# Masked cross-attention, top-2 expert routing, second cross-attention and nested-width self-attention

A Trainium2 kernel in raw Bass, and a series of changes to it. Each change is traced through the code, then its result is given.

The kernel runs four layers over 1024 tokens in two batches: cross-attention A, a mixture-of-experts layer B with shared and routed experts, cross-attention C, and self-attention D. The tensor engine takes PSUM banks from the four-bank ring `wk` in the fixed order of `JOBS`; each job signals `job_mm`, and the vector or scalar engine that empties the bank signals `job_dve` or `job_act`. The four banks of `ts` carry score rounds, hidden products and the slot-to-token product, guarded by `s_exp`, `hid_act` and other counts. For routing, the vector engine builds one-hot expert choices and slot numbers, and a one-hot product turns them into row indices; GpSimd then gathers token rows from `xs_d` and scatters expert outputs to `y_d`. Large SBUF buffers such as `pr[0]` and `pr[1]` are reused between layers, and explicit semaphore waits order the handovers.

## The inputs

The reference program's inputs, by name, type and shape:

~~~text
x: float32 [2, 512, 128]
ctx_1024: float32 [2, 77, 128]
mask_Bx1xSxS2_ik1: int32 [2, 1, 512, 77]
g_xattn: float32 [2]
g_ffn: float32 [2]
L0_xattn_Wq: float32 [128, 128]
L0_xattn_bq: float32 [128]
L0_xattn_Wk: float32 [128, 128]
L0_xattn_bk: float32 [128]
L0_xattn_Wv: float32 [128, 128]
L0_xattn_bv: float32 [128]
L0_xattn_Wo: float32 [128, 128]
L0_xattn_bo: float32 [128]
L0_ffn_router_w: float32 [128, 8]
L0_ffn_w1: float32 [8, 128, 512]
L0_ffn_b1: float32 [8, 512]
L0_ffn_w2: float32 [8, 512, 128]
L0_ffn_b2: float32 [8, 128]
L0_ffn_sw1: float32 [128, 512]
L0_ffn_sb1: float32 [512]
L0_ffn_sw2: float32 [512, 128]
L0_ffn_sb2: float32 [128]
L1_xattn_Wv: float32 [128, 128]
L1_xattn_Wk: float32 [128, 128]
L1_xattn_Wq: float32 [128, 128]
L1_xattn_Wo: float32 [128, 128]
L1_xattn_bo: float32 [128]
L1_ffn_router_prob: float32 [4, 256, 4]
L1_ffn_norm_w: float32 [128]
L1_ffn_norm_b: float32 [128]
L1_ffn_q_w: float32 [128, 128]
L1_ffn_q_b: float32 [128]
L1_ffn_k_w: float32 [128, 128]
L1_ffn_k_b: float32 [128]
L1_ffn_v_w: float32 [128, 128]
L1_ffn_v_b: float32 [128]
L1_ffn_o_w: float32 [128, 128]
L1_ffn_o_b: float32 [128]
~~~

## The kernel

This version passes the check below. Parts that the changes do not touch are left out, as marked.

~~~python
from contextlib import ExitStack
import numpy as np
import concourse.bass as bass
from concourse import mybir
F32 = mybir.dt.float32
BF16 = mybir.dt.bfloat16
I32 = mybir.dt.int32
U16 = mybir.dt.uint16
F16 = mybir.dt.float16
ALU = mybir.AluOpType
ACT = mybir.ActivationFunctionType
AX = mybir.AxisListType
P = 128
B = 2
S = 512
D = 128
NT = B * S // P
TB = S // P
H = 16
DH = D // H
NK = 77
E = 8
F = 512
FC = F // P
CAP = 320
SLOTS = E * CAP
ST = SLOTS // P
NTOK = B * S
ROWS = 2 * NTOK
H2 = 8
DH2 = D // H2
EPS = 1e-5
SHARED_SCALE = 0.1
BIG = 0x7180
ONE = 0x3F80
NONE = 4096.0
FEPS = float(np.finfo(np.float32).eps)
MASKED_ROWS = NK + 3 * H
HEADS_OF = [H2 >> e for e in range(TB)]
NQ = [P * sum(h < n for n in HEADS_OF) for h in range(H2)]
QM2 = [(e, h) for e in range(TB) for h in range(HEADS_OF[e])]
D_BANKS = [[(0, 0)], [(1, 0), (5, 384)], [(2, 0), (6, 256)], [(3, 0), (7, 256)]]
D_WIDTH = 1792
P2AT = {0: 0, 1: 512, 5: 896, 2: 1024, 6: 1280, 3: 1408, 7: 1664}
P2H4 = TB * D_WIDTH
O_AT = [[(0, 0)], [(1, 0), (4, 3 * P)], [(2, 0), (5, 2 * P), (6, 3 * P)], [(3, 0), (7, 2 * P)]]
COLS = ["bqA", "bkA", "bqD", "bkD", "nw", "nb", "zero"] + [f"hm{i}" for i in range(4)] + ["hd0", "hd1"] + \
    [f"sb1_{c}" for c in range(FC)] + [f"b1_{k}" for k in range(E * FC)]
COL = {name: i for i, name in enumerate(COLS)}
NCOL = len(COLS)
PACK = [("ident", P), ("cols", NCOL), ("wkA", P), ("ctxT", B * NK),
# ... lines 52 to 59 left out
NPACK = _at
PACK_CUT = [0, PACK_AT["wqA"][0], PACK_AT["woA"][0], NPACK]
BPACK = [("ones", P), ("identb", P), ("big4", 4 * NK), ("selA", H * NK), ("selC", 4 * NK), ("selD", 2 * P), ("tri", P),
# ... lines 63 to 67 left out
NBPACK = _at
BPACK_CUT = [0, BPACK_AT["selA"][0], NBPACK]
IN_TILES = [range(5 * (e // 2), 5 * (e // 2) + 3) if e % 2 == 0 else range(5 * (e // 2) + 3, 5 * (e // 2) + 5) for e in range(E)]
OUT_TILES = [range(5 * (e // 2), 5 * (e // 2) + 2) if e % 2 == 0 else range(5 * (e // 2) + 2, 5 * (e // 2) + 5) for e in range(E)]
AHEAD = 12
OB = 8
UNITS = [("A", 0), ("A", 1), ("C", 0), ("C", 1), ("D", 0), ("D", 1)]
UNIT = {u: i for i, u in enumerate(UNITS)}
LN = {(L, b): 2 * i + b for i, L in enumerate("ABCD") for b in range(B)}
WKB = 4
WARM_X = {("A", 0): 6, ("A", 1): 0, ("B", 0): 0, ("B", 1): 6, ("C", 0): 66, ("C", 1): 0, ("D", 0): 2, ("D", 1): 0}
def bank_jobs():
    jobs = []
    def add(who, *names):
        jobs.extend((name, who) for name in names)
    def mx(L, b, lo, hi):
        add("dve", *[("mx", L, b, n) for n in range(lo, hi)])
    def mx4(L):
        for t in (0, 2):
            add("dve", *[("mx4", L, t, i) for i in range(4)])
# ... lines 88 to 98 left out
    def wk_round(L, b):
        add("act", *[("s", L, b, j) for j in range(4)])
# ... lines 101 to 161 left out
JOBS = bank_jobs()
JOB = {name: n for n, (name, _) in enumerate(JOBS)}
WK_ROUNDS = {("A", 1): 1, ("C", 1): 2, ("D", 0): 1, ("D", 1): 1}
assert all(JOB["s", L, b, 0] % 2 == 0 for L, b in WK_ROUNDS)
def taken(n):
    who = JOBS[n][1]
    return who, sum(1 for _, w in JOBS[:n + 1] if w == who)
def build(nc, a, out):
    with ExitStack() as ctx:
        def sb(name, shape, dt=F32):
            return ctx.enter_context(nc.sbuf_tensor(name, shape, dt))
        def sem(name):
            return ctx.enter_context(nc.semaphore(name))
        def dram(name, shape, dt):
            return nc.dram_tensor(name, shape, dt, kind="Internal").ap()
        ts = ctx.enter_context(nc.psum_tensor("ts", [P, 4, 512], F32))
        wk = ctx.enter_context(nc.psum_tensor("wk", [P, WKB, 512], F32))
# ... lines 179 to 229 left out
        he = pr[0][:, FC * NTOK:FC * NTOK + 3 * FC * CAP].rearrange("p (r c n) -> p r c n", r=3, c=FC)
        xg = pr[1][:, 0:ST * D].rearrange("p (i d) -> p i d", d=D)
        xgT = pr[1][:, ST * D:ST * D + SLOTS]
        ostage = [onT[i // TB][:, D * (i % TB):D * (i % TB) + D] for i in range(OB)]
        prs = [pr[i][:, :].rearrange("p (r j n) -> p r j n", r=4, j=4) for i in range(2)]
        def pack(name):
            lo, hi = PACK_AT[name]
            return pk[:, lo:hi]
        def bpack(name):
            lo, hi = BPACK_AT[name]
            return bpk[:, lo:hi].bitcast(BF16)
        def col(name):
            at = PACK_AT["cols"][0] + COL[name]
            return pk[:, at:at + 1]
# ... lines 244 to 248 left out
        iota8 = pack("iota8").rearrange("p (t e) -> p t e", e=E)
        iota = bpack("iota")
        at, to = BPACK_AT["token"]
        token = bpk[:, at:to].bitcast(F16).rearrange("p (c t) -> p c t", c=2)
        hot_at = pr[0][:, FC * NTOK:FC * NTOK + NT * P].bitcast(F16).rearrange("p (c t n) -> p c t n", c=2, t=NT)
        tile_at, hot_tok = (pr[0][:, FC * NTOK + NT * (P + i * ST):FC * NTOK + NT * (P + i * ST + ST)].bitcast(F16).rearrange(
            "p (c t i) -> p c t i", c=2, t=NT) for i in range(2))
        gate_s = sb("gate_s", [P, 6, NT * E])
        lg, gates, gates2, cand = (gate_s[:, i, :].rearrange("p (t e) -> p t e", e=E) for i in range(4))
        rt = gate_s[:, 4:6, :].rearrange("p c (t e) -> p c t e", e=E)
        best = sb("best", [P, NT])
        sums = sb("sums", [P, NT])
        first = sb("first", [P, 2, NT])
        hotb = sb("hotb", [P, 2, NT, E], BF16)
        n1 = sb("n1", [P, E])
        g12 = sb("g12", [P, 2, NT])
        p12 = sb("p12", [P, 2, NT])
        s12 = sb("s12", [P, 2, NT])
        at_f = sb("at_f", [P, 2, NT])
        den = sb("den", [P, NT])
        slot_i = sb("slot_i", [P, 2, NT], I32)
        at_i = sb("at_i", [P, 2, 2, NT], I32)
        src_i = sb("src_i", [P, ST], I32)
        unused = sb("unused", [P, ST])
        dst_i = sb("dst_i", [P, ST], I32)
        xs_d = dram("xs_d", [ROWS, D], F32)
        y_d = dram("y_d", [ROWS, D], F32)
        x_in = [sem(f"x_in{b}") for b in range(B)]
        mask_in, maskn_in, vrow_in = sem("mask_in"), sem("maskn_in"), sem("vrow_in")
        pk_in = [sem(f"pk_in{i}") for i in range(3)]
        bpk_in = [sem(f"bpk_in{i}") for i in range(2)]
        moe_in = [sem(f"moe_in{i}") for i in range(3)]
        warm_ready, shift_ready = sem("warm_ready"), sem("shift_ready")
        mx4_mm, mx4_out = sem("mx4_mm"), sem("mx4_out")
        half_ready, vst_zero, nsp_zero, xTD_zero = sem("half_ready"), sem("vst_zero"), sem("nsp_zero"), sem("xTD_zero")
        vst2_zero = sem("vst2_zero")
        dve = sem("dve_chain")
        pol = sem("pool_chain")
        hb_ready, tg_ready, tgs_ready, bias_ready = sem("hb_ready"), sem("tg_ready"), sem("tgs_ready"), sem("bias_ready")
        mneg_ready, mnegn_ready = sem("mneg_ready"), sem("mnegn_ready")
        var_ready, rstd_ready, xn_ready, xb_ready = sem("var_ready"), sem("rstd_ready"), sem("xn_ready"), sem("xb_ready")
        job_mm, job_dve, job_act = sem("job_mm"), sem("job_dve"), sem("job_act")
        nsp_ready = sem("nsp_ready")
        s_mm, s_exp = sem("s_mm"), sem("s_exp")
        pv1_mm = sem("pv1_mm")
        x_moe = sem("x_moe")
        ex_ready, hot_ready, at_ready, dst_ready = (sem(n) for n in ("ex_ready", "hot_ready", "at_ready", "dst_ready"))
        slot_ready = sem("slot_ready")
        hid_mm, hid_act = sem("hid_mm"), sem("hid_act")
        fill_src, fill_y, xs_out = (sem(n) for n in ("fill_src", "fill_y", "xs_out"))
        rows_mm, rows_ready = sem("rows_mm"), sem("rows_ready")
        xg_in = [sem(f"xg_in{e}") for e in range(E)]
        y_in = [sem(f"y_in{b}") for b in range(B)]
        y_scats = [sem(f"y_scat{i}") for i in range(OB)]
        out_sem = sem("out_sem")
        def done(*name):
            who, value = taken(JOB[name])
            return (job_dve if who == "dve" else job_act), value
        TS_ROUNDS = [(L, b, r) for L, b in UNITS for r in range(4) if WK_ROUNDS.get((L, b)) != r]
        def s_index(L, b, r):
            return TS_ROUNDS.index((L, b, r))
        def exps_done(L, b, r):
            if WK_ROUNDS.get((L, b)) == r:
                return done("s", L, b, 3)
            return s_exp, 2 * (s_index(L, b, r) + 1)
        block = ctx.enter_context(nc.Block())
        @block.sync
        def _(sp):
            def load_pack(i):
                sl = slice(PACK_CUT[i], PACK_CUT[i + 1])
                sp.dma_start(pk[:, sl], a["pk"][:, sl]).then_inc(pk_in[i], 16)
            def load_bpack(i):
                sl = slice(BPACK_CUT[i], BPACK_CUT[i + 1])
                sp.dma_start(bpk[:, sl], a["bpk"][:, sl]).then_inc(bpk_in[i], 16)
# ... lines 323 to 337 left out
            sp.dma_start(y_d[:, :].rearrange("(c t p) d -> p (c t) d", p=P, t=NT),
                         fill[:, :].unsqueeze(1).broadcast_to([P, 2 * NT, D])).then_inc(fill_y, 16)
            xs_v = xs_d[:, :].rearrange("(c t p) d -> p c t d", p=P, t=NT)
            for b in range(B):
# ... lines 342 to 345 left out
            for i in range(OB):
                sp.wait_ge(y_scats[i], 16 * len(range(i, ST, OB)))
            for b in range(B):
                for c in range(2):
                    t = slice(TB * b, TB * b + TB)
                    sp.dma_start(y12[:, c, t, :], y_v[:, c, t, :]).then_inc(y_in[b], 16)
            for b in range(B):
                sp.wait_ge(*done("y", "D", b))
                sp.dma_start(out[:, TB * b:TB * b + TB, :], xb[:, TB * b:TB * b + TB, :]).then_inc(out_sem, 16)
            sp.wait_ge(out_sem, 32)
        @block.gpsimd
        def _(pool):
            n_own = [0]
            def own(ins):
                n_own[0] += 1
                ins.then_inc(pol, 1)
                pool.wait_ge(pol, n_own[0])
            def zero_values(L):
                own(pool.memset(vst[L][:, :, :, :, :], 0.0))
                for m in range(2):
                    pool.memset(vst[L][:, :, m, :, 16 * m + DH:16 * m + DH + 1], 1.0).then_inc(vst_zero, 1)
            def pow_rstd(L, b):
                n = 2 if L == "D" else 1
                pool.wait_ge(var_ready, LN[L, b] + 1)
                pool.tensor_tensor(rstd[:, b, 0:n, :], ve[:, b, 0:n, :],
                                   half[:, 0:n * TB].rearrange("p (n t) -> p n t", n=n), ALU.pow).then_inc(rstd_ready, 1)
            def shift_rstd(L, b):
                own(pool.tensor_scalar(shift[:, :], mv[:, b, :, 0], -1.0, None, ALU.mult))
                pool.wait_ge(rstd_ready, LN[L, b] + 1)
                pool.tensor_tensor(shift[:, :], shift[:, :], rstd[:, b, 0, :], ALU.mult).then_inc(shift_ready, 1)
# ... lines 376 to 378 left out
            pool.wait_ge(maskn_in, 16)
            pool.tensor_scalar(nspA[:, :, 0:NK], maskn, 0.0, -1.0, ALU.is_equal, ALU.mult).then_inc(mnegn_ready, 1)
            pow_rstd("A", 1)
            shift_rstd("A", 1)
# ... lines 383 to 390 left out
            BIAS = {"boA": (0, tg[:, 0:1]), "sb2": (1, tgs[:, 0:1]), "boC": (2, tg[:, 1:2]), "obD": (3, tg[:, 3:4])}
            for name, (i, gate) in BIAS.items():
                pool.tensor_scalar(bias[:, i, :], pack(name), gate, None, ALU.mult).then_inc(bias_ready, 1)
            pool.wait_ge(bias_ready, 4)
            def x_bias(L, b, i, x_ready, value):
                pool.wait_ge(x_ready, value)
                t = slice(TB * b, TB * b + TB)
                pool.tensor_tensor(xb[:, t, :], x[:, t, :], bias[:, i, :].unsqueeze(1).broadcast_to([P, TB, D]),
                                   ALU.add).then_inc(xb_ready, 1)
            for b in range(B):
                x_bias("A", b, 0, x_in[b], 16)
            pow_rstd("B", 0)
            shift_rstd("B", 0)
            for b in range(B):
                x_bias("B", b, 1, *done("y", "A", b))
            pow_rstd("B", 1)
            def gather(i):
                e = next(e for e in range(E) if i in IN_TILES[e])
                pool.indirect_dma_start(xg[:, i, :], None, xs_d, bass.IndirectOffsetOnAxis(ap=src_i[:, i:i + 1], axis=0),
                                        bounds_check=ROWS - 1, oob_is_err=False).then_inc(xg_in[e], 16)
            def scatter(i):
                pool.wait_ge(*done("eo", i))
                pool.indirect_dma_start(y_d, bass.IndirectOffsetOnAxis(ap=dst_i[:, i:i + 1], axis=0),
                                        ostage[i % OB], None, bounds_check=ROWS - 1, oob_is_err=False).then_inc(y_scats[i % OB], 16)
            pool.wait_ge(xs_out, 16 * 2 * B)
            pool.wait_ge(rows_ready, 1)
            for i in range(AHEAD):
                gather(i)
            pool.wait_ge(dst_ready, 1)
            pool.wait_ge(fill_y, 16)
            for i in range(ST):
                scatter(i)
                if AHEAD + i < ST:
                    gather(AHEAD + i)
            for b in range(B):
                pow_rstd("C", b)
            shift_rstd("C", 1)
            pool.wait_ge(nsp_ready, UNIT["C", 0] + 1)
            for b in range(B):
                x_bias("C", b, 2, x_moe, b + 1)
            pool.wait_ge(job_mm, JOB["eo", ST - 1] + 1)
            own(pool.memset(vst2, 0.0))
            pool.memset(vst2[:, :, :, :, DH2:DH2 + 1], 1.0).then_inc(vst2_zero, 1)
            for b in range(B):
                pow_rstd("D", b)
                pool.wait_ge(rstd_ready, LN["D", b] + 1)
                own(pool.tensor_scalar(rtg[:, b, :], rstd[:, b, 0, :], tg[:, 3:4], None, ALU.mult))
                for t in range(TB):
                    m = pool.tensor_scalar(xb[:, TB * b + t, :], x[:, TB * b + t, :], mv[:, b, t, 0:1], rtg[:, b, t:t + 1],
# ... lines 440 to 447 left out
        def _(pe):
            seen = [0]
            def bank(*name):
                n = JOB[name]
                assert n == seen[0], (name, JOBS[seen[0]])
                seen[0] += 1
                if n >= WKB:
                    who, value = taken(n - WKB)
                    if who != "pe":
                        pe.wait_ge(job_dve if who == "dve" else job_act, value)
                return wk[:, n % WKB, :]
            def keep_warm(w, n):
                for _ in range(n):
                    m = pe.matmul(w, warm[:, 0:P], warm[:, :], start=True, stop=True)
                return m if n else None
            def fill(L, b, n):
                keep_warm(bank("fill", L, b), n).then_inc(job_mm, 1)
            def after(*name):
                pe.wait_ge(*done(*name))
            def columns(L, b):
                return xTD[:, b, :] if L == "D" else xT[:, S * b:S * b + S]
            def transposes_x(L, b):
                w = bank("xT", L, b)
                keep_warm(w, WARM_X[L, b])
                for t in range(TB):
                    pe.wait_ge(xn_ready, TB * LN[L, b] + t + 1)
                    m = pe.transpose(w[:, P * t:P * t + P], xn[:, TB * b + t, :], ident)
                m.then_inc(job_mm, 1)
            def project(name, L, b, wait_products=0):
                w = bank(name, L, b)
                keep_warm(w, wait_products)
                after("xT", L, b)
                if name == "v":
# ... lines 481 to 485 left out
            def context_keys(L):
                w = bank("k", L)
                pe.matmul(w[:, 0:B * NK], pack(f"wk{L}"), ctxT, start=True, stop=True).then_inc(job_mm, 1)
            def context_values(L):
                w = bank("v", L)
                for b in range(B):
                    m = pe.matmul(w[0:NK, P * b:P * b + P], ctxT[:, NK * b:NK * b + NK], pack(f"wv{L}"),
                                  start=True, stop=(L == "C"))
                    if L == "A":
                        m = pe.matmul(w[0:NK, P * b:P * b + P], vrow[0:1, P:P + NK], vrow[0:1, 0:P], start=False, stop=True)
                m.then_inc(job_mm, 1)
            def any_kept(b):
                w = bank("some", b)
                pe.wait_ge(mneg_ready, b + 1)
                pe.matmul(w, onesb[0:NK, :], mnegT[:, S * b:S * b + S], start=True, stop=True).then_inc(job_mm, 1)
            def maxima4(L, t):
                if t % 2 == 0:
                    first = JOB["mx4", L, t, 0]
                    banks = {(first + i) % WKB: bank("mx4", L, t, i) for i in range(4)}
                else:
                    banks = {j: ts[:, j, :] for j in range(4)}
                    if t == 3:
                        pe.wait_ge(mx4_out, 1 if L == "A" else 3)
                    elif L == "C":
                        pe.wait_ge(hid_act, 2 * FC + FC * E)
                if t == 0:
                    if L == "C":
                        keep_warm(banks[0], 3)
                    after("q", L, 0)
                    after("k", L)
                if L == "A":
                    for j in range(4):
                        pe.matmul(banks[j][:, 0:4 * NK], mnegT[:, P * t:P * t + P], bpack("big4")[0:NK, :],
                                  start=True, stop=False, skip_group_check=True)
                for j in range(4):
                    m = pe.matmul(banks[j][:, 0:4 * NK], qT[0][32 * j:32 * j + 32, P * t:P * t + P],
                                  kblk[L][32 * j:32 * j + 32, 0, :, :].rearrange("p i k -> p (i k)"),
                                  start=(L == "C"), stop=True, skip_group_check=True)
                if t % 2 == 0:
                    m.then_inc(job_mm, 4)
                else:
                    m.then_inc(mx4_mm, 1)
            def maxima(L, b, lo, hi):
                if lo == 0:
                    after("q", L, b)
                    after(*(("k", "D", b) if L == "D" else ("k", L)))
                pairs = [range(n, min(n + 2, hi)) for n in range(lo, hi, 2)]
                for pair in pairs:
                    banks = {}
                    for n in pair:
                        banks[n] = bank("mx", L, b, n)
                        if L == "A":
                            t = n // 4
                            pe.matmul(banks[n][:, 0:4 * NK], mnegT[:, S * b + P * t:S * b + P * t + P], bpack("big4")[0:NK, :],
                                      start=True, stop=False, skip_group_check=True)
                    for n in pair:
                        if L == "D":
                            e, h = QM2[n]
                            j, v = h % 4, h // 4
                            m = pe.matmul(banks[n], qT[b][32 * j:32 * j + 32, P * e:P * e + P], kd[32 * j:32 * j + 32, b, v, :],
                                          start=True, stop=True)
                        else:
                            t, j = n // 4, n % 4
                            m = pe.matmul(banks[n][:, 0:4 * NK], qT[b][32 * j:32 * j + 32, P * t:P * t + P],
                                          kblk[L][32 * j:32 * j + 32, b, :, :].rearrange("p i k -> p (i k)"),
                                          start=(L == "C"), stop=True, skip_group_check=True)
                        m.then_inc(job_mm, 1)
            def transposes_max(L, b, wait_products=0):
                w = bank("nT", L, b)
                keep_warm(w, wait_products)
                w = w.bitcast(BF16)
                pe.wait_ge(nsp_ready, UNIT[L, b] + 1)
# ... lines 558 to 564 left out
            def score_banks(L, b, r):
                if WK_ROUNDS.get((L, b)) == r:
                    return [bank("s", L, b, j) for j in range(4)], job_mm, 2
                n = s_index(L, b, r)
                if n > 0:
                    pe.wait_ge(s_exp, 2 * n)
                return [ts[:, j, :] for j in range(4)], s_mm, 1
            def scores(L, b, r):
                banks, full, count = score_banks(L, b, r)
                if r == 0:
                    after("nT", L, b)
# ... lines 576 to 596 left out
            def scores_h4(b):
# ... lines 598 to 602 left out
                pe.matmul(w.rearrange("p (k q) -> p k q", k=TB), selD[0:32, 1, :], nsT[b][0:32, 0:P].unsqueeze(1).broadcast_to([32, TB, P]),
                          start=False, stop=True, skip_group_check=True).then_inc(job_mm, 1)
            def values(L, b, k):
                w = bank("pv", L, b, k)
# ... lines 607 to 628 left out
            def token_major(L, b, k, wait_products=0):
                w = bank("tm", L, b, k)
                keep_warm(w, wait_products)
                after("pv", L, b, k)
                for t in range(TB):
                    m = pe.transpose(w[:, P * t:P * t + P], oT[b][:, k, P * t:P * t + P], ident)
                m.then_inc(job_mm, 1)
            def channel_major(L, b, wait_products=0):
                w = bank("onT", L, b)
                keep_warm(w, wait_products)
                after("tm", L, b, 1)
                for t in range(TB):
                    m = pe.transpose(w[:, P * t:P * t + P], on[b][:, t, :], ident)
                m.then_inc(job_mm, 1)
            def project_out(L, b, wait_products=0):
                w = bank("y", L, b)
                keep_warm(w, wait_products)
                after("onT", L, b)
                for t in range(TB):
                    m = pe.matmul(w[:, P * t:P * t + P], onT[b][:, P * t:P * t + P], pack(f"wo{L}"), start=True, stop=True)
                m.then_inc(job_mm, 1)
            def token_major_d(b, wait_products=0):
                w = bank("tm", "D", b)
                keep_warm(w, wait_products)
                after("pv", "D", b)
                for t in range(TB):
                    n = P if t < TB - 1 else 96
                    m = pe.transpose(w[:, P * t:P * t + n], oT[b][0:n, 0, P * t:P * t + P], ident[0:n, 0:n])
                m.then_inc(job_mm, 1)
            def channel_major_d(b, wait_products=0):
                w = bank("onT", "D", b)
                keep_warm(w, wait_products)
                after("tm", "D", b)
                for e in range(TB):
# ... lines 663 to 665 left out
            def project_out_d(b, wait_products=0):
                w = bank("y", "D", b)
                keep_warm(w, wait_products)
                after("onT", "D", b)
                for e in range(TB):
                    n = D >> e
                    m = pe.matmul(w[:, P * e:P * e + n], onT[b][0:n, P * e:P * e + P], pack("woD")[0:n, 0:n], start=True, stop=True)
                m.then_inc(job_mm, 1)
            def logits(b):
                w = bank("logits", b)
                after("xT", "B", b)
                if b == 0:
                    pe.wait_ge(moe_in[0], 48)
                for t in range(TB):
                    m = pe.matmul(w[:, E * t:E * t + E], xT[:, S * b + P * t:S * b + P * t + P], rw[:, :], start=True, stop=True)
                m.then_inc(job_mm, 1)
            def positions(c, wait_products):
                w = bank("pos", c)
                keep_warm(w, wait_products)
                pe.wait_ge(hot_ready, c + 3)
                chosen = hotb[:, c, :, :].rearrange("p t e -> p (t e)")
                wv = w[:, 0:NT * E].rearrange("p (t e) -> p t e", t=NT)
                pe.matmul(w[:, 0:NT * E], bpack("tri"), chosen, start=True, stop=False, skip_group_check=True)
                for t in range(NT - 1):
                    m = pe.matmul(wv[:, t + 1:, :], onesb, hotb[:, c, t, :].unsqueeze(1).broadcast_to([P, NT - 1 - t, E]),
                                  start=False, stop=(c == 1 and t == NT - 2), skip_group_check=True)
                if c == 0:
                    m = pe.matmul(w[:, NT * E:2 * NT * E], onesb, chosen, start=False, stop=True, skip_group_check=True)
                m.then_inc(job_mm, 1)
            def hidden(n, lhs, rhs, width):
                if n >= 4:
                    pe.wait_ge(hid_act, n - 3)
                elif n == 0:
                    pe.wait_ge(s_exp, 2 * (s_index("A", 1, 3) + 1))
                pe.matmul(ts[:, n % 4, 0:width], lhs, rhs, start=True, stop=True).then_inc(hid_mm, 1)
            def shared_hidden(b, lo, hi):
                for c in range(lo, hi):
                    hidden(FC * b + c, sw1[:, P * c:P * c + P], xT[:, S * b:S * b + S], S)
# ... lines 704 to 714 left out
            def slot_tokens():
                pe.wait_ge(hid_act, 5)
                for c in range(2):
                    pe.wait_ge(at_ready, 2 * c + 2)
                    for t in range(NT):
                        m = pe.matmul(ts[:, 0, 0:ST], hot_at[:, c, t, :], hot_tok[:, c, t, :],
                                      start=(c == t == 0), stop=(c == 1 and t == NT - 1))
                m.then_inc(rows_mm, 1)
            def gathered(e):
                w = bank("xg", e)
                pe.wait_ge(xg_in[e], 16 * len(IN_TILES[e]))
                for j, i in enumerate(IN_TILES[e]):
                    m = pe.transpose(w[:, P * j:P * j + P], xg[:, i, :], ident)
                m.then_inc(job_mm, 1)
            def expert_hidden(e):
                if e == 0:
                    pe.wait_ge(moe_in[1], 16 * (E // 2))
                after("xg", e)
                for c in range(FC):
                    hidden(2 * FC + FC * e + c, w1[:, e, P * c:P * c + P], xgT[:, CAP * e:CAP * e + CAP], CAP)
# ... lines 735 to 882 left out
        def _(act):
            def job(*name):
                n = JOB[name]
                act.wait_ge(job_mm, n + 1)
                return wk[:, n % WKB, :]
            def copy_out(dst, *name):
                act.activation(dst, job(*name), ACT.Copy).then_inc(job_act, 1)
            def take_xT(L, b):
                copy_out(xT[:, S * b:S * b + S], "xT", L, b)
            def normalize(L, b):
                act.wait_ge(rstd_ready, LN[L, b] + 1)
                act.wait_ge(shift_ready, {"A": 1, "B": 2, "C": 3}[L])
                for t in range(TB):
                    act.activation(xn[:, TB * b + t, :], x[:, TB * b + t, :], ACT.Identity, scale=rstd[:, b, 0, t:t + 1],
                                   bias=shift[:, t:t + 1]).then_inc(xn_ready, 1)
# ... lines 898 to 905 left out
            def take_context_values(L):
                act.wait_ge(vst_zero, 2 if L == "A" else 4)
                w = job("v", L)[0:NK, 0:2 * D].rearrange("p (c m j d) -> p c m j d", c=2 * B, m=2, j=4)
                for m_ in range(2):
                    m = act.activation(vst[L][:, :, m_, :, 16 * m_:16 * m_ + DH], w[:, :, m_, :, :], ACT.Copy)
                m.then_inc(job_act, 1)
            def take_k2(b):
                w = job("k", "D", b)
                if b == 0:
                    act.wait_ge(hb_ready, 2)
                for v in range(2):
                    m = act.activation(kd[:, b, v, :], w, ACT.Identity, scale=col(f"hd{v}"), bias=hbd[:, v:v + 1])
                m.then_inc(job_act, 1)
# ... lines 919 to 936 left out
            def exp_h4(b):
                act.activation(pr[UNIT["D", b] % 2][:, P2H4:P2H4 + S], job("h4", b), ACT.Exp).then_inc(job_act, 1)
# ... lines 939 to 952 left out
            def first_unit(L):
                exps(L, 0, 0)
                exps(L, 0, 1)
                exps(L, 0, 2)
                copy_out(oT[0][:, 0, :], "pv", L, 0, 0)
                exps(L, 0, 3)
                copy_out(oT[0][:, 1, :], "pv", L, 0, 1)
# ... lines 960 to 977 left out
            for n in range(2 * FC):
                b, c = n // FC, n % FC
                act.wait_ge(hid_mm, n + 1)
                act.activation(hs[:, c, S * b:S * b + S], ts[:, n % 4, :], ACT.Silu, bias=col(f"sb1_{c}")).then_inc(hid_act, 1)
            for e in range(E):
                n = P * len(IN_TILES[e])
                at = P * IN_TILES[e][0]
                act.activation(xgT[:, at:at + n], job("xg", e)[:, 0:n], ACT.Copy).then_inc(job_act, 1)
                if e >= 3:
                    last = 5 * ((e - 3) // 2) + (2 if (e - 3) % 2 == 0 else 4)
                    act.wait_ge(job_mm, JOB["eo", last] + 1)
                for c in range(FC):
                    n = 2 * FC + FC * e + c
                    act.wait_ge(hid_mm, n + 1)
                    act.activation(he[:, e % 3, c, :], ts[:, n % 4, 0:CAP], ACT.Silu, bias=col(f"b1_{FC * e + c}")).then_inc(hid_act, 1)
            take_xT("C", 0)
            copy_out(qT[0][:, :], "q", "C", 0)
# ... lines 995 to 998 left out
            def take_q2(b):
                act.activation(qT[b][:, :], job("q", "D", b), ACT.Identity, bias=col("bqD")).then_inc(job_act, 1)
# ... lines 1001 to 1029 left out
        def _(v):
            n_own = [0]
            def own(ins):
                n_own[0] += 1
                ins.then_inc(dve, 1)
                v.wait_ge(dve, n_own[0])
            def job(*name):
                n = JOB[name]
                v.wait_ge(job_mm, n + 1)
                return wk[:, n % WKB, :]
            def norm_stats(L, b):
# ... lines 1041 to 1046 left out
                if L == "D":
                    v.tensor_scalar(ve[:, b, 1, :], mv[:, b, :, 1], 1.0 + EPS, EPS * EPS, ALU.mult, ALU.add)
                v.tensor_scalar(ve[:, b, 0, :], mv[:, b, :, 1], EPS, None, ALU.add).then_inc(var_ready, 1)
            def norm(L, b):
                v.wait_ge(rstd_ready, LN[L, b] + 1)
                for t in range(TB):
                    v.tensor_scalar(xn[:, TB * b + t, :], x[:, TB * b + t, :], mv[:, b, t, 0:1],
                                    rstd[:, b, 1 if L == "D" else 0, t:t + 1], ALU.subtract, ALU.mult).then_inc(xn_ready, 1)
# ... lines 1055 to 1095 left out
            def take_nT(L, b):
                rows = MASKED_ROWS if L == "A" else P
                w = job("nT", L, b).bitcast(BF16)
                v.tensor_copy(nsT[b][0:rows, :], w[0:rows, 0:S]).then_inc(job_dve, 1)
            def mask_terms(b):
                if b == 0:
                    v.wait_ge(mask_in, 16)
                v.tensor_scalar(mnegT[:, S * b:S * b + S], maskT[:, S * b:S * b + S], 0.0, -1.0, ALU.is_equal, ALU.mult).then_inc(mneg_ready, 1)
            def take_any_kept(b):
                w = job("some", b)
                v.tensor_scalar(someB[b][:, :], w, 0.5 - NK, None, ALU.is_gt).then_inc(job_dve, 1)
            def take_q(b):
                w = job("q", "A", b)
                v.wait_ge(*done("some", b))
                v.scalar_tensor_tensor(qT[b][:, :], w, col("bqA"), someB[b][:, :], ALU.add, ALU.mult).then_inc(job_dve, 1)
# ... lines 1111 to 1160 left out
            def take_v2(b):
                w = job("v", "D", b)
                v.wait_ge(vst2_zero, 1)
                v.tensor_tensor(vst2[:, b, :, :, 0:DH2], w.rearrange("p (t h d) -> p t h d", t=TB, d=DH2),
                                pack("vbD").rearrange("p (h d) -> p h d", d=DH2).unsqueeze(1).broadcast_to([P, TB, H2, DH2]),
                                ALU.add).then_inc(job_dve, 1)
            def take_logits(b):
                w = job("logits", b)
                lv = w[:, 0:TB * E].rearrange("p (t e) -> p t e", e=E)
                t = slice(TB * b, TB * b + TB)
                own(v.tensor_reduce(best[:, t], lv, AX.X, ALU.max))
                v.tensor_tensor(lg[:, t, :], lv, best[:, t].unsqueeze(2).broadcast_to([P, TB, E]), ALU.subtract).then_inc(job_dve, 1)
            def take_onT(b):
                w = job("onT", "D", b)
                for e in range(TB):
                    n = D >> e
                    m = v.tensor_copy(onT[b][0:n, P * e:P * e + P], w[0:n, P * e:P * e + P])
                m.then_inc(job_dve, 1)
# ... lines 1179 to 1182 left out
            hd = PACK_AT["cols"][0] + COL["hd0"]
            v.tensor_scalar(hb[:, :], pk[:, hm:hm + 4], col("bkA"), None, ALU.mult).then_inc(hb_ready, 1)
            v.tensor_scalar(hbd[:, :], pk[:, hd:hd + 2], col("bkD"), None, ALU.mult).then_inc(hb_ready, 1)
            v.wait_ge(x_in[0], 16)
            norm_stats("A", 0)
# ... lines 1188 to 1200 left out
            v.wait_ge(tg_ready, 1)
            v.tensor_scalar(tgs[:, :], tg[:, 2:3], SHARED_SCALE, None, ALU.mult).then_inc(tgs_ready, 1)
            take_maxima("A", 1, 0, 12)
            divide("A", 0, 0)
# ... lines 1205 to 1216 left out
            def wide(row):
                return row.unsqueeze(2).broadcast_to([P, row.shape[1], E])
            def choose_first(b):
                t = slice(TB * b, TB * b + TB)
                v.wait_ge(*done("logits", b))
                own(v.scalar_tensor_tensor(cand[:, t, :], lg[:, t, :], 0.0, iota8[:, t, :], ALU.is_equal, ALU.mult))
                own(v.tensor_reduce(first[:, 0, t], cand[:, t, :], AX.X, ALU.min))
                v.tensor_tensor(hotb[:, 0, t, :], iota8[:, t, :], wide(first[:, 0, t]), ALU.is_equal).then_inc(hot_ready, 1)
            def choose_second(b):
                t = slice(TB * b, TB * b + TB)
                v.wait_ge(ex_ready, b + 1)
                v.wait_ge(hot_ready, 2 * b + 1)
                own(v.scalar_tensor_tensor(gates2[:, t, :], hotb[:, 0, t, :], 0.0, gates[:, t, :], ALU.is_equal, ALU.mult))
                own(v.tensor_reduce(g12[:, 1, t], gates2[:, t, :], AX.X, ALU.max))
                own(v.tensor_tensor(cand[:, t, :], gates2[:, t, :], wide(g12[:, 1, t]), ALU.is_equal))
                own(v.tensor_tensor(cand[:, t, :], cand[:, t, :], iota8[:, t, :], ALU.mult))
                own(v.tensor_reduce(first[:, 1, t], cand[:, t, :], AX.X, ALU.min))
                v.tensor_tensor(hotb[:, 1, t, :], iota8[:, t, :], wide(first[:, 1, t]), ALU.is_equal).then_inc(hot_ready, 1)
            def slots(c):
                own(v.tensor_scalar(s12[:, c, :], first[:, c, :], float(CAP), float(CAP * E + P), ALU.mult, ALU.add))
                w = job("pos", c)
                wv = w[:, 0:NT * E].rearrange("p (t e) -> p t e", t=NT)
                if c == 0:
                    v.tensor_tensor(rt[:, c, :, :], wv, hotb[:, c, :, :], ALU.mult)
                    v.tensor_reduce(n1[:, :], w[:, NT * E:2 * NT * E].rearrange("p (t e) -> p e t", e=E), AX.X, ALU.add).then_inc(job_dve, 1)
                    v.wait_ge(*done("pos", 0))
                    v.tensor_scalar(n1[:, :], n1[:, :], float(CAP), None, ALU.min)
                else:
                    v.tensor_tensor(rt[:, c, :, :], wv, n1[:, :].unsqueeze(1).broadcast_to([P, NT, E]), ALU.add).then_inc(job_dve, 1)
                    v.wait_ge(*done("pos", 1))
                    own(v.tensor_tensor(rt[:, c, :, :], rt[:, c, :, :], hotb[:, c, :, :], ALU.mult))
                own(v.tensor_reduce(p12[:, c, :], rt[:, c, :, :], AX.X, ALU.add))
                own(v.tensor_tensor(s12[:, c, :], s12[:, c, :], p12[:, c, :], ALU.add))
                own(v.scalar_tensor_tensor(slot_i[:, c, :], p12[:, c, :], float(CAP), s12[:, c, :], ALU.is_lt, ALU.mult))
                v.tensor_scalar(at_i[:, 0, c, :], slot_i[:, c, :], P - 1, None, ALU.bitwise_and)
                v.tensor_scalar(at_i[:, 1, c, :], slot_i[:, c, :], 7, None, ALU.logical_shift_right).then_inc(slot_ready, 1)
            def tile_columns(c):
                v.wait_ge(slot_ready, c + 1)
                own(v.tensor_tensor(tile_at[:, c, :, :], iota[:, 1:ST + 1].unsqueeze(1).broadcast_to([P, NT, ST]),
                                    at_i[:, 1, c, :].unsqueeze(2).broadcast_to([P, NT, ST]), ALU.is_equal))
                v.tensor_tensor(hot_tok[:, c, :, :], tile_at[:, c, :, :],
                                token[:, c, :].unsqueeze(2).broadcast_to([P, NT, ST]), ALU.mult).then_inc(at_ready, 1)
            def place_columns(c):
                own(v.tensor_copy(at_f[:, c, :], at_i[:, 0, c, :]))
                for t in range(NT):
                    m = v.tensor_scalar(hot_at[:, c, t, :], iota, at_f[:, c, t:t + 1], None, ALU.is_equal)
                m.then_inc(at_ready, 1)
            choose_first(0)
            choose_second(0)
            take_logits(1)
            choose_first(1)
            choose_second(1)
            slots(0)
            slots(1)
            for c in range(2):
                tile_columns(c)
                place_columns(c)
            v.wait_ge(rows_mm, 1)
            v.tensor_scalar(src_i[:, :], ts[:, 0, 0:ST], NTOK - 0.5, None, ALU.add)
            v.tensor_scalar(unused[:, :], ts[:, 0, 0:ST], 0.0, NONE, ALU.is_equal, ALU.mult).then_inc(rows_ready, 1)
            v.wait_ge(rows_ready, 1)
            v.tensor_tensor(dst_i[:, :], src_i[:, :], unused[:, :], ALU.add).then_inc(dst_ready, 1)
            own(v.tensor_reduce(sums[:, :], gates[:, :, :], AX.X, ALU.add))
            own(v.reciprocal(sums[:, :], sums[:, :]))
            v.tensor_tensor(g12[:, 1, :], g12[:, 1, :], sums[:, :], ALU.mult)
            own(v.tensor_copy(g12[:, 0, :], sums[:, :]))
            own(v.scalar_tensor_tensor(g12[:, :, :], p12[:, :, :], float(CAP), g12[:, :, :], ALU.is_lt, ALU.mult))
            own(v.tensor_tensor(den[:, :], g12[:, 0, :], g12[:, 1, :], ALU.add))
            own(v.tensor_scalar(den[:, :], den[:, :], FEPS, None, ALU.max))
            own(v.reciprocal(den[:, :], den[:, :]))
            own(v.tensor_scalar(den[:, :], den[:, :], tg[:, 2:3], None, ALU.mult))
            own(v.tensor_tensor(g12[:, :, :], g12[:, :, :], den[:, :].unsqueeze(1).broadcast_to([P, 2, NT]), ALU.mult))
            for b in range(B):
                v.wait_ge(xb_ready, 2 + b + 1)
                w = job("sh", b)
                xv = xb[:, TB * b:TB * b + TB, :].rearrange("p t d -> p (t d)")
                v.scalar_tensor_tensor(xv, w, tgs[:, 0:1], xv, ALU.mult, ALU.add).then_inc(job_dve, 1)
            v.wait_ge(moe_in[2], 16 * (E // 2 + 1))
            for i in range(ST):
                w = job("eo", i)
                if i >= OB:
# ... lines 1298 to 1360 left out
def head_columns():
    val = [(4 * j + r) * DH + d for r in range(4) for j in range(4) for d in range(DH)]
    att = [(4 * j + 2 * k + m) * DH + d for k in range(2) for j in range(4) for m in range(2) for d in range(DH)]
    mat = [(4 * v + j) * DH2 + d for j in range(4) for v in range(2) for d in range(DH2)]
    return val, att, mat
def layout(inp):
    val, att, mat = head_columns()
    f = np.float32
    def wide(row):
        return np.broadcast_to(np.asarray(row, f), (P, len(row)))
# ... lines 1371 to 1381 left out
    parts = {
# ... lines 1383 to 1390 left out
        "iota8": wide(np.tile(np.arange(E) - E, NT)),
# ... lines 1392 to 1409 left out
    def as_bf16(values):
        return (np.ascontiguousarray(values, f).view(np.uint32) >> 16).astype(np.uint16)
# ... lines 1412 to 1429 left out
def kernel(**inputs):
# ... lines 1431 to 1434 left out
    for name, arr in layout({name: np.asarray(value) for name, value in inputs.items()}).items():
        arr = np.ascontiguousarray(arr)
        arrays[f"in_{name}"] = arr
        args[name] = nc.dram_tensor(f"in_{name}", arr.shape, mybir.dt.from_np(arr.dtype), kind="ExternalInput").ap()
    out = nc.dram_tensor("out_x", (P, NT, D), F32, kind="ExternalOutput").ap()
# ... lines 1440 to 1443 left out
~~~

## The check

Each version is built for the chip and then run in the instruction-level simulator with its race detector on. The run must end, and the outputs must be finite and agree with the reference within bounds. A version can fail by a data race (a PSUM bank conflict among them), a semaphore race, a deadlock, NaN or inf, wrong values, a read of memory that it has not written, or a refusal by the build. The simulator fills memory that was never written with NaN and refuses most reads of bytes that still belong to an earlier tile.

## Change 1, to the kernel above

~~~diff
--- before.py
+++ after.py
@@ -1257,10 +1257,8 @@
                 v.tensor_tensor(hot_tok[:, c, :, :], tile_at[:, c, :, :],
                                 token[:, c, :].unsqueeze(2).broadcast_to([P, NT, ST]), ALU.mult).then_inc(at_ready, 1)
             def place_columns(c):
-                own(v.tensor_copy(at_f[:, c, :], at_i[:, 0, c, :]))
-                for t in range(NT):
-                    m = v.tensor_scalar(hot_at[:, c, t, :], iota, at_f[:, c, t:t + 1], None, ALU.is_equal)
-                m.then_inc(at_ready, 1)
+                v.tensor_tensor(hot_at[:, c, :, :], iota.unsqueeze(1).broadcast_to([P, NT, P]),
+                                at_i[:, 0, c, :].unsqueeze(2).broadcast_to([P, NT, P]), ALU.is_equal).then_inc(at_ready, 1)
             choose_first(0)
             choose_second(0)
             take_logits(1)
~~~

The change replaces the float copy into `at_f` and the per-tile compares of `place_columns` with one broadcast `tensor_tensor` that compares `iota` with `at_i` directly and writes `hot_at`. Two things are to be checked: whether `at_i[:, 0, c, :]` is completely written before `place_columns` reads it, and whether comparing int32 `at_i` with `iota` gives the one-hot values in `hot_at` that `slot_tokens` needs.

`slots(c)` ends with two VectorE writes to `at_i`: plane 0 by `bitwise_and` with `P - 1`, then plane 1 by the shift, which carries `.then_inc(slot_ready, 1)`. `tile_columns(c)` waits for `slot_ready` at `c + 1`, and its two `tensor_tensor` instructions, the first under `own`, stand before `place_columns(c)`. The Trainium skill (VectorE: DVE Perf Modes) states that a semaphore or one intervening instruction removes a stale same-engine read. Plane 0 is older than the counted plane 1 write, so it is complete when it is read.

The mask limits plane 0 to 0 through 127. VectorE computes in fp32 and converts integers exactly below 2^24, so `is_equal` sees the same numbers that the copy in `at_f` held; `tile_columns` already compares `iota` with int32 `at_i`. Both broadcasts have shape `[P, NT, P]`, 128 by 8 by 128, which is that of `hot_at[:, c, :, :]`, and the F16 results are 1.0 or 0.0. Each `place_columns` still adds one to `at_ready`, so `slot_tokens` meets its waits of 2 and 4 with both operands written.

Verdict: it passes the check.

Result: the version passed the check.

## Change 2, on top of change 1

~~~diff
--- before.py
+++ after.py
@@ -264,12 +264,12 @@
         g12 = sb("g12", [P, 2, NT])
         p12 = sb("p12", [P, 2, NT])
         s12 = sb("s12", [P, 2, NT])
-        at_f = sb("at_f", [P, 2, NT])
         den = sb("den", [P, NT])
         slot_i = sb("slot_i", [P, 2, NT], I32)
         at_i = sb("at_i", [P, 2, 2, NT], I32)
         src_i = sb("src_i", [P, ST], I32)
         unused = sb("unused", [P, ST])
+        row0 = sb("row0", [P, 1], I32)
         dst_i = sb("dst_i", [P, ST], I32)
         xs_d = dram("xs_d", [ROWS, D], F32)
         y_d = dram("y_d", [ROWS, D], F32)
@@ -300,7 +300,7 @@
         xg_in = [sem(f"xg_in{e}") for e in range(E)]
         y_in = [sem(f"y_in{b}") for b in range(B)]
         y_scats = [sem(f"y_scat{i}") for i in range(OB)]
-        out_sem = sem("out_sem")
+        out_sem, xg_first = sem("out_sem"), sem("xg_first")
         def done(*name):
             who, value = taken(JOB[name])
             return (job_dve if who == "dve" else job_act), value
@@ -405,6 +405,8 @@
                 x_bias("B", b, 1, *done("y", "A", b))
             pow_rstd("B", 1)
             def gather(i):
+                if i == ST - 1:
+                    pool.wait_ge(xg_first, 16)
                 e = next(e for e in range(E) if i in IN_TILES[e])
                 pool.indirect_dma_start(xg[:, i, :], None, xs_d, bass.IndirectOffsetOnAxis(ap=src_i[:, i:i + 1], axis=0),
                                         bounds_check=ROWS - 1, oob_is_err=False).then_inc(xg_in[e], 16)
@@ -413,6 +415,9 @@
                 pool.indirect_dma_start(y_d, bass.IndirectOffsetOnAxis(ap=dst_i[:, i:i + 1], axis=0),
                                         ostage[i % OB], None, bounds_check=ROWS - 1, oob_is_err=False).then_inc(y_scats[i % OB], 16)
             pool.wait_ge(xs_out, 16 * 2 * B)
+            own(pool.memset(row0[:, :], 0))
+            pool.indirect_dma_start(xg[:, ST - 1, :], None, xs_d, bass.IndirectOffsetOnAxis(ap=row0[:, :], axis=0),
+                                    bounds_check=ROWS - 1, oob_is_err=False).then_inc(xg_first, 16)
             pool.wait_ge(rows_ready, 1)
             for i in range(AHEAD):
                 gather(i)
@@ -509,8 +514,7 @@
                     elif L == "C":
                         pe.wait_ge(hid_act, 2 * FC + FC * E)
                 if t == 0:
-                    if L == "C":
-                        keep_warm(banks[0], 3)
+                    keep_warm(banks[0], 3)
                     after("q", L, 0)
                     after("k", L)
                 if L == "A":
@@ -534,7 +538,9 @@
                     banks = {}
                     for n in pair:
                         banks[n] = bank("mx", L, b, n)
-                        if L == "A":
+                        if L != "A":
+                            keep_warm(banks[n], 1)
+                        else:
                             t = n // 4
                             pe.matmul(banks[n][:, 0:4 * NK], mnegT[:, S * b + P * t:S * b + P * t + P], bpack("big4")[0:NK, :],
                                       start=True, stop=False, skip_group_check=True)
@@ -1270,8 +1276,8 @@
                 tile_columns(c)
                 place_columns(c)
             v.wait_ge(rows_mm, 1)
-            v.tensor_scalar(src_i[:, :], ts[:, 0, 0:ST], NTOK - 0.5, None, ALU.add)
-            v.tensor_scalar(unused[:, :], ts[:, 0, 0:ST], 0.0, NONE, ALU.is_equal, ALU.mult).then_inc(rows_ready, 1)
+            v.tensor_scalar(src_i[:, :], ts[:, 0, 0:ST], NTOK - 0.5, None, ALU.add).then_inc(rows_ready, 1)
+            own(v.tensor_scalar(unused[:, :], ts[:, 0, 0:ST], 0.0, NONE, ALU.is_equal, ALU.mult))
             v.wait_ge(rows_ready, 1)
             v.tensor_tensor(dst_i[:, :], src_i[:, :], unused[:, :], ALU.add).then_inc(dst_ready, 1)
             own(v.tensor_reduce(sums[:, :], gates[:, :, :], AX.X, ALU.add))
~~~

The change adds an early gather through `row0` and extra `keep_warm` matmuls, removes `at_f`, and moves the `rows_ready` increment from the `unused` instruction to the `src_i` one. Two things are to be checked: whether the early gather writes `xg[:, ST - 1, :]` only after earlier users of `pr[1]` finish, and whether the read of `ts` into `unused` is ordered before `expert_hidden` overwrites that bank.

`xg` is `pr[1][:, 0:ST * D]`, and `UNIT` gives ("A", 1) the index 1, so that unit's probabilities lie there first. Ahead of the early gather GpSimd passes `x_bias("B", b, 1, *done("y", "A", b))` for `b = 1`. That `y` follows `after("onT", L, b)`, `after("tm", L, b, 1)` and `after("pv", L, b, k)`, so the readers of `pr[1]` have finished. This place holds.

VectorE now adds to `rows_ready` at the `src_i` instruction. The `unused` instruction comes next, reads `ts[:, 0, 0:ST]`, and adds only to `dve`, on which `own` makes VectorE itself wait. At `rows_ready` 1 GpSimd issues gathers 0 to 2; `xg_in[0]` reaches 48, `gathered(0)` transposes, and ScalarE copies into `xgT`. `expert_hidden(0)` then calls `hidden` with `n` = 8, and 8 % 4 selects `ts[:, 0, 0:320]`. Its waits are `moe_in[1]`, `after("xg", e)` and `hid_act` at 5, and the latest VectorE step behind this chain is the `src_i` increment.

The read into `unused` and that matmul share bank 0 on all 128 partitions unordered. The Trainium skill (PSUM — Partial Sum Buffer) states that the hardware does not arbitrate such a pair.

Verdict: it fails with a data race.

Result: the version failed with a data race.

~~~text
PsumBankConflict: PSUM bank conflict (core 0): PE WRITE(ts) and the earlier DVE READ(ts) both use PSUM bank 0, partitions 0-31, and nothing orders them: the earlier instruction is DVE instruction #142 and engine PE is only synchronized with DVE instructions through #141. Two engines may not access one 2048-byte PSUM bank within the same 32-partition quadrant at the same time, reads included and whether or not their bytes overlap (here partitions 0-127 on DVE and 0-127 on PE): the bank is one single-ported RAM per partition and the hardware does not arbitrate. On trn2 the NEFF runs to completion and NRT reports TRAINIUM_NC_ERROR_TYPE_PSUM_COLLISION (NRT_EXEC_COMPLETED_WITH_ERR, code 1004), a colliding read can return corrupted data and a colliding Activation or DVE write is mostly dropped; measured for every pairing of a PE write, an Activation read or write and a DVE read or write in one block, clean across quadrants and across banks. Order the two with a semaphore wait, or put them on different banks. (neuron-cc's scheduler fences such pairs, in a pass concourse does not run; Tile serializes the accesses to each PSUM bank.)
[cut]
~~~

## Change 3, on top of change 1

~~~diff
--- before.py
+++ after.py
@@ -270,6 +270,7 @@
         at_i = sb("at_i", [P, 2, 2, NT], I32)
         src_i = sb("src_i", [P, ST], I32)
         unused = sb("unused", [P, ST])
+        row0 = sb("row0", [P, 1], I32)
         dst_i = sb("dst_i", [P, ST], I32)
         xs_d = dram("xs_d", [ROWS, D], F32)
         y_d = dram("y_d", [ROWS, D], F32)
@@ -300,7 +301,7 @@
         xg_in = [sem(f"xg_in{e}") for e in range(E)]
         y_in = [sem(f"y_in{b}") for b in range(B)]
         y_scats = [sem(f"y_scat{i}") for i in range(OB)]
-        out_sem = sem("out_sem")
+        out_sem, xg_first = sem("out_sem"), sem("xg_first")
         def done(*name):
             who, value = taken(JOB[name])
             return (job_dve if who == "dve" else job_act), value
@@ -405,6 +406,8 @@
                 x_bias("B", b, 1, *done("y", "A", b))
             pow_rstd("B", 1)
             def gather(i):
+                if i == ST - 1:
+                    pool.wait_ge(xg_first, 16)
                 e = next(e for e in range(E) if i in IN_TILES[e])
                 pool.indirect_dma_start(xg[:, i, :], None, xs_d, bass.IndirectOffsetOnAxis(ap=src_i[:, i:i + 1], axis=0),
                                         bounds_check=ROWS - 1, oob_is_err=False).then_inc(xg_in[e], 16)
@@ -413,6 +416,9 @@
                 pool.indirect_dma_start(y_d, bass.IndirectOffsetOnAxis(ap=dst_i[:, i:i + 1], axis=0),
                                         ostage[i % OB], None, bounds_check=ROWS - 1, oob_is_err=False).then_inc(y_scats[i % OB], 16)
             pool.wait_ge(xs_out, 16 * 2 * B)
+            own(pool.memset(row0[:, :], 0))
+            pool.indirect_dma_start(xg[:, ST - 1, :], None, xs_d, bass.IndirectOffsetOnAxis(ap=row0[:, :], axis=0),
+                                    bounds_check=ROWS - 1, oob_is_err=False).then_inc(xg_first, 16)
             pool.wait_ge(rows_ready, 1)
             for i in range(AHEAD):
                 gather(i)
@@ -509,8 +515,7 @@
                     elif L == "C":
                         pe.wait_ge(hid_act, 2 * FC + FC * E)
                 if t == 0:
-                    if L == "C":
-                        keep_warm(banks[0], 3)
+                    keep_warm(banks[0], 3)
                     after("q", L, 0)
                     after("k", L)
                 if L == "A":
@@ -534,7 +539,9 @@
                     banks = {}
                     for n in pair:
                         banks[n] = bank("mx", L, b, n)
-                        if L == "A":
+                        if L != "A":
+                            keep_warm(banks[n], 1)
+                        else:
                             t = n // 4
                             pe.matmul(banks[n][:, 0:4 * NK], mnegT[:, S * b + P * t:S * b + P * t + P], bpack("big4")[0:NK, :],
                                       start=True, stop=False, skip_group_check=True)
~~~

The change adds an early gather through `row0` into the last tile of `xg`, makes `gather(ST - 1)` wait on `xg_first`, and adds `keep_warm` matmuls in `maxima4` and `maxima`. Two things are to be checked: whether the early gather starts only after the last reader of those bytes of `pr[1]`, and whether the later matmuls in each warmed bank replace what `keep_warm` wrote wherever it is read.

`xg[:, ST - 1, :]` is columns 2432 to 2559 of `pr[1]`, the buffer of unit ("A", 1). Before the early gather GpSimd waits in `x_bias` for `done("y", "A", 1)`, and `y` follows `onT`, `tm` and `pv` of that unit through their `after` calls, so the probabilities have been consumed. `xs_out` at 64 covers the source rows, and `own` completes `row0`. The early gather adds to `xg_first`, which `gather(19)` awaits at 16. `xg_in[7]` still counts only gathers 18 and 19, the 32 that `gathered(7)` needs.

`bank` waits for the previous consumer before `keep_warm` writes. In `maxima4` layer A follows with the `mnegT` product, `start=True`, over columns 0 to 307, then the `qT` product adds with `start=False`. In `maxima` layer C uses `start=(L == "C")` over the same 308 columns, and D uses `start=True` over all 512. Each `start=True` overwrites the warm values. Columns 308 to 511 for A and C lie outside the job's product, and held leftovers of earlier ring jobs before. These `keep_warm` calls carry no increment, so `job_mm` counts stay as they were.

Verdict: it passes the check.

Result: the version passed the check.

## Change 4, on top of change 3

~~~diff
--- before.py
+++ after.py
@@ -264,7 +264,6 @@
         g12 = sb("g12", [P, 2, NT])
         p12 = sb("p12", [P, 2, NT])
         s12 = sb("s12", [P, 2, NT])
-        at_f = sb("at_f", [P, 2, NT])
         den = sb("den", [P, NT])
         slot_i = sb("slot_i", [P, 2, NT], I32)
         at_i = sb("at_i", [P, 2, 2, NT], I32)
@@ -406,8 +405,6 @@
                 x_bias("B", b, 1, *done("y", "A", b))
             pow_rstd("B", 1)
             def gather(i):
-                if i == ST - 1:
-                    pool.wait_ge(xg_first, 16)
                 e = next(e for e in range(E) if i in IN_TILES[e])
                 pool.indirect_dma_start(xg[:, i, :], None, xs_d, bass.IndirectOffsetOnAxis(ap=src_i[:, i:i + 1], axis=0),
                                         bounds_check=ROWS - 1, oob_is_err=False).then_inc(xg_in[e], 16)
~~~

The change deletes the unused-looking buffer `at_f` and removes the wait on `xg_first` from `gather`, leaving the early gather and its increment in place. Two things are to be checked: whether no instruction still refers to `at_f`, and whether the early gather's write of `xg[:, ST - 1, :]` is ordered before the write of the same bytes by `gather(ST - 1)`.

In the printed kernel `at_f` was filled by the `tensor_copy` in `place_columns` and read by the per-tile compares there. The version it starts from has one `tensor_tensor` in their place, whose inputs are `iota` and `at_i[:, 0, c, :]`. The deleted buffer has lost both its writer and its reader.

The early gather goes out on the GpSimd queue before gathers 0, 1 and 2, which bring `xg_in[0]` to the 48 that `gathered(0)` awaits. The Trainium skill (DMA: Bandwidth & Descriptors) states that for a GpSimd-issued DMA all 16 engines post their +1, and that this write lands only after every earlier write from that engine. At 48, therefore, every engine has landed its share of the early gather.

`gather(19)` is issued in the loop at `i` = 7, after `scatter(0)` has waited for `done("eo", 0)`. Tile 0 holds expert 0's slots 0 to 127, made from `he[:, 0]`, which needs `after("xg", 0)` and thus `gathered(0)`. The early write has landed before `gather(19)` starts, and `gathered(7)` reads its rows after `xg_in[7]` reaches 32.

Verdict: it passes the check.

Result: the version passed the check.

## Change 5, on top of change 3

~~~diff
--- before.py
+++ after.py
@@ -264,7 +264,6 @@
         g12 = sb("g12", [P, 2, NT])
         p12 = sb("p12", [P, 2, NT])
         s12 = sb("s12", [P, 2, NT])
-        at_f = sb("at_f", [P, 2, NT])
         den = sb("den", [P, NT])
         slot_i = sb("slot_i", [P, 2, NT], I32)
         at_i = sb("at_i", [P, 2, 2, NT], I32)
@@ -515,7 +514,8 @@
                     elif L == "C":
                         pe.wait_ge(hid_act, 2 * FC + FC * E)
                 if t == 0:
-                    keep_warm(banks[0], 3)
+                    if L == "C":
+                        keep_warm(banks[0], 3)
                     after("q", L, 0)
                     after("k", L)
                 if L == "A":
@@ -539,9 +539,7 @@
                     banks = {}
                     for n in pair:
                         banks[n] = bank("mx", L, b, n)
-                        if L != "A":
-                            keep_warm(banks[n], 1)
-                        else:
+                        if L == "A":
                             t = n // 4
                             pe.matmul(banks[n][:, 0:4 * NK], mnegT[:, S * b + P * t:S * b + P * t + P], bpack("big4")[0:NK, :],
                                       start=True, stop=False, skip_group_check=True)
@@ -689,7 +687,7 @@
             def positions(c, wait_products):
                 w = bank("pos", c)
                 keep_warm(w, wait_products)
-                pe.wait_ge(hot_ready, c + 3)
+                pe.wait_ge(hot_ready, c + 1)
                 chosen = hotb[:, c, :, :].rearrange("p t e -> p (t e)")
                 wv = w[:, 0:NT * E].rearrange("p (t e) -> p t e", t=NT)
                 pe.matmul(w[:, 0:NT * E], bpack("tri"), chosen, start=True, stop=False, skip_group_check=True)
~~~

The change removes `at_f`, takes out the `keep_warm` matmuls in `maxima` and those of layer A in `maxima4`, and makes `positions` wait for `hot_ready` at `c + 1` instead of `c + 3`. Two things are to be checked: whether that count guarantees that `hotb[:, c, :, :]` is written for both batches, and whether each bank in `maxima` still begins with a `start=True` matmul.

VectorE issues `choose_first(0)`, `choose_second(0)`, `take_logits(1)`, `choose_first(1)` and `choose_second(1)` in that order, and each `choose` adds one to `hot_ready`. Count 1 therefore means `hotb[:, 0, 0:4, :]` and count 2 adds `hotb[:, 1, 0:4, :]`. Tiles 4 to 7 of plane 0 are written at count 3, those of plane 1 at count 4. `positions(0)` now waits for `c + 1` = 1, yet `chosen` is `hotb[:, 0, :, :]`, all eight tiles. By that count the `tri` matmul may start while VectorE still has `choose_second(0)`, with its wait on `ex_ready`, and the whole of batch 1 ahead of it. It reads tiles 4 to 7 of `hotb` before their first write. For `c` = 1 the wait of 2 is short by the same two increments.

In `maxima` layer A opens each bank with the `mnegT` product, `start=True`; layer C has `start=(L == "C")`, which is true, and D has `start=True`. Each bank there still begins by overwriting, so the second place holds. The fault lies in `positions(0)`, whose matmul consumes unwritten bytes of `hotb`.

Verdict: it reads memory that it has not written, or goes out of bounds.

Result: the version read memory that it had not written, or went out of bounds.

~~~text
RuntimeError: Attempt to read data for sbuf tensor hotb (id: 64) accessed memory that's partially uninitialized
~~~
